# A change to a kernel

A Trainium2 kernel in raw Bass. Each change is traced through the code before it is run; then its result is given, and at the end why.

## The inputs

From the reference program:

~~~python
kernel_name = 'mk_flamingo_gated_d2_seqx_r8_f6c735'
~~~

The reference program's inputs, by name, type and shape:

~~~text
x: float32 [32, 64, 256]
ctx_512: float32 [32, 64, 64]
g_xattn: float32 [2]
g_ffn: float32 [2]
L0_xattn_q_norm_w: float32 [256]
L0_xattn_k_norm_w: float32 [64]
L0_xattn_w_out: float32 [256, 256]
L0_ffn_router_scale: float32 [256]
L0_ffn_gate_w: float32 [256, 8]
L0_ffn_gate_up: float32 [8, 256, 512]
L0_ffn_down: float32 [8, 256, 256]
L0_ffn_per_expert_scale: float32 [8]
L1_xattn_Wq: float32 [2048, 256]
L1_xattn_w_kc_q: float32 [16, 128, 192]
L1_xattn_w_kc_kv: float32 [16, 128, 64]
L1_xattn_W_qr: float32 [16, 192, 64]
L1_xattn_W_kr: float32 [16, 64, 64]
L1_xattn_Wo: float32 [256, 2048]
L1_ffn_gate_w: float32 [256, 768]
L1_ffn_up_w: float32 [256, 768]
L1_ffn_down_w: float32 [768, 256]
L1_ffn_gate_scale: float32 [768]
L1_ffn_up_scale: float32 [768]
L1_ffn_down_scale: float32 [256]
~~~

## The kernel

This version passes the check below. Parts that the changes do not touch are left out, as marked.

~~~python
import concourse.bass as bass
from concourse import mybir
from contextlib import ExitStack
FP32 = mybir.dt.float32
F32R = mybir.dt.float32r
BF16 = mybir.dt.bfloat16
I32 = mybir.dt.int32
U32 = mybir.dt.uint32
ALU = mybir.AluOpType
ACT = mybir.ActivationFunctionType
AX = mybir.AxisListType
B, S, C, DCTX = 32, 64, 256, 64
P = 128
NT = B * S // P
NBLK, TPB = NT // 4, 4
BT = TPB * P
CT = C // P
H, HD, KVH = 16, 16, 4
NE, ED = 8, 256
KD, DCQ, R = 128, 192, 64
# ... lines 21 to 30 left out
class Link:
    def __init__(self, eng, sem, base=0):
        self.eng, self.sem, self.base, self.n = eng, sem, base, 0
    def __call__(self, ins):
        ins.then_inc(self.sem, 1)
        self.n += 1
        self.eng.wait_ge(self.sem, self.base + self.n)
def rsqrt(nc, link, y, v, tmp):
    link(nc.vector.tensor_scalar(tmp.bitcast(I32), v.bitcast(I32), 1, None, ALU.logical_shift_right))
    estimate = 0x5F3759DF - (3 << 23) - (1 << 31)
    link(nc.vector.tensor_scalar(y.bitcast(I32), tmp.bitcast(I32), -1.0, float(estimate), ALU.mult, ALU.add))
    for i in range(3):
        link(nc.vector.scalar_tensor_tensor(tmp, v, 4.0 ** (3 - i), y, ALU.mult, ALU.mult))
        link(nc.vector.tensor_tensor(tmp, tmp, y, ALU.mult))
        link(nc.vector.scalar_tensor_tensor(y, tmp, -3.0, y, ALU.add, ALU.mult))
def split_passes(hi, lo):
    return ((hi[0], hi[1]), (lo[0], hi[1]), (hi[0], lo[1]))
def ln_rstd(nc, g, link, second_eps=None):
    bn, mean, var, d = g["bn"], g["mean"][:], g["var"][:], g["ta"][:, 0]
    link(nc.vector.tensor_tensor(d, bn[:, :, 1], bn[:, :, 4], ALU.subtract))
    link(nc.vector.tensor_tensor(var, bn[:, :, 2], bn[:, :, 5], ALU.add))
    nc.vector.tensor_tensor(mean, bn[:, :, 1], bn[:, :, 4], ALU.add)
# ... lines 53 to 55 left out
    link(nc.vector.scalar_tensor_tensor(var, d, 0.25, var, ALU.mult, ALU.add))
    v = g["ta"]
    if second_eps is None:
        link(nc.vector.tensor_scalar(v[:, 0], var, LN_EPS, None, ALU.add))
        rsqrt(nc, link, g["r"][:, 0], v[:, 0], g["tb"][:, 0])
    else:
        nc.vector.tensor_scalar(v[:, 0], var, LN_EPS, None, ALU.add)
        link(nc.vector.tensor_scalar(v[:, 1], var, 1.0 + second_eps, LN_EPS * second_eps, ALU.mult, ALU.add))
        rsqrt(nc, link, g["r"][:], v[:], g["tb"][:])
        link(nc.vector.tensor_tensor(v[:, 0], v[:, 0], g["r"][:, 0], ALU.mult))
        link(nc.vector.tensor_tensor(g["r2"][:], v[:, 0], g["r"][:, 1], ALU.mult))
def stack_kernel(nc, a, out):
    top = ExitStack()
    def scope(stack, phase=""):
        def sb(name, shape, dt=FP32):
            return stack.enter_context(nc.sbuf_tensor(phase + name, shape, dt))
        def pb(name, shape, dt=FP32):
            return stack.enter_context(nc.psum_tensor(phase + name, shape, dt))
        def sem(name):
            return stack.enter_context(nc.semaphore(phase + name))
        return sb, pb, sem
    with top:
        sb, _, _ = scope(top)
        g = {
            "x": sb("x_res", [P, NT, C]),
            "const": sb("const", [P, C_MASK]),
            "kvr": sb("kv_roped_dup", [P, B, DCTX]),
            "mhi": sb("m_hi", [P, CT, H * DCTX], F32R),
# ... lines 84 to 91 stand in the diff
            "dsg": sb("ffn_down_scale", [P, C]),
            "bn": sb("bn_stats", [P, NT, 6]),
            "mean": sb("mean", [P, NT]),
            "var": sb("variance", [P, NT]),
            "r": sb("rstd", [P, 2, NT]),
            "r2": sb("second_rstd", [P, NT]),
            "ta": sb("small_a", [P, 2, NT]),
            "tb": sb("small_b", [P, 2, NT]),
        }
        with ExitStack() as es:
            sbm, _, _ = scope(es)
            g["whi"] = sbm("moe_hi", [P, NE, 1536], F32R)
            g["wlo"] = sbm("moe_lo", [P, NE, 1536], F32R)
            with ExitStack() as es0:
# ... lines 106 to 108 left out
                g["kr"] = sb0("k_roped", [P, NT, DCTX])
# ... lines 110 to 124 left out
def setup_phase(nc, a, g, sb, pb, sem):
    ident = g["const"][:, C_ID:C_ID + P]
    ctx = sb("ctx_tok", [P, NT, DCTX])
    kn = sb("k_normed", [P, NT, DCTX])
    rk = sb("k_rstd", [P, NT])
    ms = sb("k_mean_sq", [P, NT])
    tmp = sb("newton", [P, NT])
    kt1 = sb("k_cos", [P, NT, DCTX])
    kt2 = sb("k_sin", [P, NT, DCTX])
# ... lines 134 to 140 left out
    gw = sb("router_w", [P, CT, NE])
    rsc = sb("router_scale", [P, CT])
    mask = sb("mask", [P, 512])
    ps_w = pb("ps_woutT", [P, 512])
# ... lines 145 to 148 left out
    with nc.Block() as block:
# ... lines 150 to 158 left out
        def _(act):
# ... lines 160 to 170 left out
            act.dma_start(gw[:], a["L0_ffn_gate_w"].rearrange("(t p) e -> p t e", p=P)).then_inc(s_small, 16)
# ... lines 172 to 180 left out
            act.activation(g["woutT"][:], ps_w[:], ACT.Copy)
# ... lines 182 to 184 left out
        def _(pe):
            pe.wait_ge(s_const, 16)
            pe.wait_ge(s_wo, 4 * 16)
            for g2 in range(2):
                for ot in range(2):
                    last = nc.tensor.transpose(ps_w[:, (2 * g2 + ot) * P:(2 * g2 + ot + 1) * P],
                                               wout[:, ot, g2 * P:(g2 + 1) * P], ident)
            last.then_inc(s_wt, 1)
        @block.vector
        def _(dve):
            link = Link(dve, s_v)
            dve.wait_ge(s_ctx, 16)
            link(nc.vector.tensor_tensor(kn[:], ctx[:], ctx[:], ALU.mult))
            link(nc.vector.tensor_reduce(ms[:], kn[:], AX.X, ALU.add))
            link(nc.vector.tensor_scalar(ms[:], ms[:], 1.0 / DCTX, RMS_EPS, ALU.mult, ALU.add))
# ... lines 200 to 203 left out
            for w, nh, cw, sw in ((qw, H, g["cqw"], g["sqw"]), (kw, KVH, ckw, skw)):
# ... lines 205 to 209 left out
            nc.vector.tensor_tensor(kt1[:], kn[:], bc(ckw[:], 1, NT), ALU.mult)
            k4, s4 = (v.rearrange("p t (h d) -> p t h d", d=HD) for v in (kn[:], kt2[:]))
            w4 = bc(skw[:].rearrange("p (h d) -> p h d", d=HD), 1, NT)
            nc.vector.tensor_tensor(s4[:, :, :, 0:8], k4[:, :, :, 8:16], w4[:, :, :, 0:8], ALU.mult)
            link(nc.vector.tensor_tensor(s4[:, :, :, 8:16], k4[:, :, :, 0:8], w4[:, :, :, 8:16], ALU.mult))
            link(nc.vector.tensor_tensor(g["kr"][:], kt1[:], kt2[:], ALU.add))
            nc.vector.tensor_copy(g["identb"][:], ident)
# ... lines 217 to 222 left out
            dve.wait_ge(s_small, 8 * 16)
            link(last)
            for t in range(CT):
                nc.vector.tensor_scalar(gw[:, t], gw[:, t], rsc[:, t:t + 1], float(C) ** -0.5,
# ... lines 227 to 234 stand in the diff
            ln_rstd(nc, g, link, RMS_EPS)
        @block.gpsimd
        def _(pool):
            link = Link(pool, s_g)
# ... lines 239 to 242 left out
            link(nc.gpsimd.tensor_tensor(g["kvr"][:, :, 0:32], g["ctxdup"][:, :, 32:64], bc(sin1[:, 0:32], 1, B), ALU.mult))
            link(nc.gpsimd.tensor_tensor(g["kvr"][:, :, 32:64], g["ctxdup"][:, :, 0:32], bc(sin1[:, 32:64], 1, B), ALU.mult))
            link(nc.gpsimd.tensor_tensor(g["kvr"][:], kv1[:], g["kvr"][:], ALU.add))
def attn0_phase(nc, a, g, sb, pb, sem):
    ident = g["const"][:, C_ID:C_ID + P]
    VW = HD + 1
    HH = H // 2
# ... lines 250 to 255 left out
    kbd = sb("k_blockdiag", [P, 4, 4, S])
    pr_ = sb("probs", [P, H, S])
    pT = sb("probsT", [P, H // 2, P])
    vbd = sb("v_blockdiag", [P, 2, KVH, 2 * VW])
    on = sb("heads_out", [P, H, HD])
    oT = sb("heads_outT", [P, 2, P])
    mx = sb("score_max", [P, H])
    rec = sb("sum_recip", [P, H])
    stage = sb("moe_stage", [P, 1536])
    ps_s = pb("ps_scores", [P, 2, 512])
    ps_pT = pb("ps_probsT", [P, H // 2, P])
    ps_qk = pb("ps_qkT", [P, 4, P])
    ps_o = pb("ps_heads", [P, 512])
    ps_oT = pb("ps_headsT", [P, 512])
    ps_y = pb("ps_y", [P, 512])
    pso = ps_o[:, 0:H * VW]
# ... lines 272 to 278 left out
    with nc.Block() as block:
        @block.sync
        def _(sp):
# ... lines 282 to 289 left out
            with sp.Fori(1, NE) as e:
# ... lines 291 to 293 left out
        def _(pool):
# ... lines 295 to 300 left out
            def repeat_k(t, first=False):
                if not first:
# ... lines 303 to 305 left out
            def values(t, first=False):
                if not first:
                    pool.wait_ge(s_pv, t)
                dst = vbd[:].rearrange("p b g (h w) -> p (b g) h w", w=VW)[:, :, :, 0:HD]
                src = g["ctxdup"][:, bass.ds(2 * t, 2), :].rearrange("p b (g d) -> p (b g) d", d=HD)
                nc.gpsimd.tensor_tensor(dst, bc(src, 2, 2), bc(bc(half, 1, 2 * KVH), 3, HD), ALU.mult).then_inc(s_vb, 1)
            def expert(e):
                pool.wait_ge(s_whi, e + 1)
                nc.gpsimd.tensor_tensor(g["wlo"][:, e, :], stage[:], g["whi"][:, e, :].bitcast(FP32),
                                        ALU.subtract).then_inc(s_wlo, 1)
            ones = vbd[:].rearrange("p b g (h w) -> p (b g) h w", w=VW)[:, :, :, HD]
            nc.gpsimd.tensor_copy(ones, bc(half, 1, 2 * KVH)).then_inc(s_v0, 1)
            repeat_k(0, first=True)
# ... lines 319 to 321 left out
            def step(t, first=False):
                repeat_k(t + 2)
                rotate(t + 2)
                values(t, first)
            step(0, first=True)
# ... lines 327 to 336 left out
        def _(dve):
            def rope_norm(t):
                nc.vector.tensor_scalar(qn[:], g["x"][:, t, :], g["mean"][:, bass.ds(t, 1)], g["r"][:, 1, bass.ds(t, 1)],
                                        ALU.subtract, ALU.mult).then_inc(s_qn, 1)
                dve.wait_ge(s_qn, t + 1)
                nc.vector.tensor_tensor(qc[:], qn[:], g["cqw"][:], ALU.mult).then_inc(s_qc, 1)
            def rope_sum(t, first=False):
                dve.wait_ge(s_qc, t + 1)
                dve.wait_ge(s_rot, 2 * (t + 1))
                if not first:
                    dve.wait_ge(s_qkT, t)
                nc.vector.tensor_tensor(qr[:], qc[:], qs[:], ALU.add).then_inc(s_qr, 1)
            def shift(t, j):
# ... lines 350 to 353 left out
                hs = slice(HH * j, HH * (j + 1))
                sv = ps_s[:, j].rearrange("p (h k) -> p h k", k=S)
                nc.vector.tensor_reduce(mx[:, hs], sv, AX.X, ALU.max).then_inc(s_mx, 1)
                dve.wait_ge(s_mx, n)
                nc.vector.tensor_tensor(pr_[:, hs], sv, bc(mx[:, hs], 2, S), ALU.subtract).then_inc(s_sh, 1)
# ... lines 359 to 364 left out
            def residual(t):
                dve.wait_ge(s_y, t + 1)
                nc.vector.scalar_tensor_tensor(g["x"][:, t, :], ps_y[:, 0:C], g["tg"][:, 0:1], g["x"][:, t, :],
                                               ALU.mult, ALU.add).then_inc(s_x, 1)
# ... lines 369 to 395 left out
        def _(act):
# ... lines 397 to 408 left out
            def probsT(t):
                act.wait_ge(s_pT, t + 1)
                nc.scalar.activation(pT[:], ps_pT[:], ACT.Copy).then_inc(s_pTe, 1)
            def headsT(t):
                act.wait_ge(s_oT, t + 1)
                nc.scalar.activation(oT[:], ps_oT[:, 0:2 * P], ACT.Copy).then_inc(s_oTe, 1)
            def expert(e):
                act.wait_ge(s_wl, 32 * (e + 1))
                nc.scalar.activation(g["whi"][:, e, :], stage[:], ACT.Copy).then_inc(s_whi, 1)
            def step(t, first=False, scores=True, keys=True):
# ... lines 419 to 421 left out
                if scores:
# ... lines 423 to 430 left out
            step(0, first=True)
# ... lines 432 to 439 left out
            step(15, scores=False, keys=False)
            headsT(15)
        @block.tensor
        def _(pe):
            def qkT(t):
# ... lines 445 to 447 left out
                for c in range(2):
                    nc.tensor.transpose(ps_qk[:, c], qr[:, c * P:(c + 1) * P], ident)
                for c in range(2):
                    last = nc.tensor.transpose(ps_qk[:, 2 + c], kr[:, c * P:(c + 1) * P], ident)
                last.then_inc(s_qkT, 1)
            def scores(t):
                pe.wait_ge(s_qkE, t + 1)
                for g2 in range(2):
                    nc.tensor.matmul(ps_s[:, g2], g["identb"][:], g["maskb"][:], start=True, stop=False,
                                     skip_group_check=True)
                    for b2 in range(2):
                        for ct in range(2):
                            o = ct * 256
                            last = nc.tensor.matmul(ps_s[64 * b2:64 * b2 + 64, g2, o:o + 256],
                                                    qT[64 * g2:64 * g2 + 64, ct, 64 * b2:64 * b2 + 64],
                                                    kbd[64 * g2:64 * g2 + 64, 2 * ct + b2],
                                                    start=False, stop=True, skip_group_check=True)
                    last.then_inc(s_sc, 1)
            def probsT(t):
                pe.wait_ge(s_pr, 2 * t + 2)
                for q in range(H // 2):
                    last = nc.tensor.transpose(ps_pT[:, q], pr_[:, 2 * q:2 * q + 2].rearrange("p h k -> p (h k)"), ident)
                last.then_inc(s_pT, 1)
            def heads(t):
                pe.wait_ge(s_pTe, t + 1)
                pe.wait_ge(s_vb, t + 1)
                for b2 in range(2):
                    for q in range(H // 2):
                        kvh = 2 * ((q // 2) % 2) + q // 4
                        last = nc.tensor.matmul(pso[64 * b2:64 * b2 + 64, q * 2 * VW:(q + 1) * 2 * VW],
                                                pT[:, q, 64 * b2:64 * b2 + 64], vbd[:, b2, kvh],
                                                start=True, stop=True)
                last.then_inc(s_pv, 1)
            def headsT(t):
                pe.wait_ge(s_on, t + 1)
                ov = on[:].rearrange("p (c h) d -> p c (h d)", c=2)
                for c in range(2):
                    last = nc.tensor.transpose(ps_oT[:, c * P:(c + 1) * P], ov[:, c], ident)
# ... lines 486 to 491 left out
            def step(t, first=False, next_scores=True, keys=True):
                probsT(t)
                if not first:
                    headsT(t - 1)
                if next_scores:
                    scores(t + 1)
                if not first:
# ... lines 499 to 504 left out
            scores(0)
            qkT(1)
            step(0, first=True)
            with pe.Fori(1, NT - 2) as t:
                step(t)
            step(NT - 2, keys=False)
            step(NT - 1, next_scores=False, keys=False)
            headsT(NT - 1)
            project(NT - 1)
def moe_phase(nc, a, g, sb, pb, sem):
    ident = g["const"][:, C_ID:C_ID + P]
    y = sb("y", [P, TPB, C])
    yhi = sb("yT_hi", [P, CT, BT], F32R)
    ylo = sb("yT_lo", [P, CT, BT], F32R)
    gl = sb("gelu", [P, 2, BT])
    ac = sb("act", [P, 2, BT])
    ahi = sb("act_hi", [P, 2, 2, BT], F32R)
    alo = sb("act_lo", [P, 2, 2, BT], F32R)
    lg = sb("logits", [P, TPB, NE])
    pb_ = sb("router_probs", [P, TPB, NE])
# ... lines 525 to 530 left out
    c0 = sb("comb0", [P, TPB, NE])
    c1 = sb("comb1", [P, TPB, NE])
    comb = sb("comb", [P, TPB, NE])
# ... lines 534 to 545 left out
    ps_g = [pb(f"ps_gate{f}", [P, BT]) for f in range(2)]
    ps_u = [pb(f"ps_up{f}", [P, BT]) for f in range(2)]
    ps_t = pb("ps_yT", [P, CT, BT])
    ps_d = pb("ps_down", [P, TPB, C])
    s_v = sem("dve_step")
    s_yn, s_yt, s_yh, s_yl = sem("y_normed"), sem("y_transposed"), sem("y_hi"), sem("y_lo")
    s_lg, s_rx, s_re = sem("logits_ready"), sem("router_shifted"), sem("router_exp")
    s_gu, s_gl, s_ac, s_ah, s_al = sem("gate_up_ready"), sem("gelu_ready"), sem("act_ready"), sem("act_hi"), sem("act_lo")
# ... lines 554 to 560 stand in the diff
        @block.sync
        def _(sp):
            def load(gr):
                hs = bass.ds(GH * gr, GH)
                hk = bass.ds(KD * GH * gr, KD * GH)
                sp.dma_start(wkcq[:], a["L1_xattn_w_kc_q"][hs].rearrange("h k q -> k h q")).then_inc(s_wl, 16)
                for t in range(2):
                    src = a["L1_xattn_W_qr"][hs, 96 * t:96 * t + 96, :].rearrange("h q r -> q h r")
                    sp.dma_start(wqr[:, t], src).then_inc(s_wl, 16)
                sp.dma_start(wkr[:], a["L1_xattn_W_kr"][hs].rearrange("h d r -> d h r")).then_inc(s_wl, 16)
                src = a["L1_xattn_Wq"].rearrange("(h k) c -> k h c", k=KD)[:, hs, :]
                sp.dma_start(wq[:], src).then_inc(s_wl, 16)
                sp.dma_start(wkv[:], a["L1_xattn_w_kc_kv"][hs].rearrange("h k d -> k h d")).then_inc(s_wl, 16)
                src = a["L1_xattn_Wo"].rearrange("(t o) n -> o t n", o=P)[:, :, hk]
                sp.dma_start(wo[:], src).then_inc(s_wl, 16)
# ... lines 576 to 580 left out
        def _(dve):
            def normed(k):
                for u in range(TPB):
                    t = TPB * k + u
                    nc.vector.tensor_scalar(y[:, u], g["x"][:, t, :], g["mean"][:, bass.ds(t, 1)], g["r"][:, 0, bass.ds(t, 1)],
                                            ALU.subtract, ALU.mult).then_inc(s_yn, 1)
            def low(k):
                dve.wait_ge(s_yh, k + 1)
                nc.vector.tensor_tensor(ylo[:], ps_t[:], yhi[:].bitcast(FP32), ALU.subtract).then_inc(s_yl, 1)
            def shift(k):
# ... lines 591 to 601 stand in the diff
                link(nc.vector.tensor_tensor(pb_[:], pb_[:], bc(m4[:], 2, NE), ALU.mult))
                dve.sem_inc(s_pw, 1)
                for u in range(TPB):
                    last = nc.vector.max(top8[:, u], pb_[:, u])
                link(last)
                link(nc.vector.tensor_tensor(s4[:], top8[:, :, 0], top8[:, :, 1], ALU.add))
# ... lines 608 to 613 left out
                link(nc.vector.reciprocal(m4[:], s4[:]))
                link(nc.vector.tensor_tensor(tw[:], top8[:, :, 0:2], bc(m4[:], 2, 2), ALU.mult))
                iota = bc(g["const"][:, C_IOTA:C_IOTA + NE], 1, TPB)
                for c, j in ((c0, 0), (c1, 1)):
# ... lines 618 to 624 stand in the diff
            def mix(k, e):
                for u in range(TPB):
                    t = TPB * k + u
                    if u % 2 == 0:
                        dve.wait_ge(s_dn, 2 * NE * k + (2 * e + u // 2 + 1))
                    if e:
                        dve.wait_ge(s_mix, TPB * NE * k + (TPB * (e - 1) + u + 1))
                    nc.vector.scalar_tensor_tensor(g["x"][:, t, :], ps_d[:, u], comb[:, u, e:e + 1], g["x"][:, t, :],
                                                   ALU.mult, ALU.add).then_inc(s_mix, 1)
            def statistics(k):
                for u in range(TPB):
                    t = TPB * k + u
                    dve.wait_ge(s_mix, TPB * NE * k + (TPB * (NE - 1) + u + 1))
                    nc.vector.bn_stats(g["bn"][:, t, :], g["x"][:, t, :])
            def products(k, e):
                n = MT * k + (e + 1)
                if e == 0:
                    dve.wait_ge(s_mt, n)
                    nc.vector.tensor_copy(kcqT, ps_t[0:96].rearrange("p t (h k) -> p t h k", h=GH)).then_inc(s_me, 1)
                elif e == 1:
                    dve.wait_ge(s_mt, n)
                    nc.vector.tensor_copy(a1T[:], ps_t[:, 0, 0:2 * KD].rearrange("p (h k) -> p h k", h=2)).then_inc(s_me, 1)
                elif e == 3:
                    dve.wait_ge(s_mt, n)
                    nc.vector.tensor_copy(a2[:], ps_t[:, :, 0:2 * DCTX].rearrange("p h (q d) -> p h q d", q=2)).then_inc(s_me, 1)
                elif e == 4:
                    dve.wait_ge(s_me, ME * k + 6)
                    nc.vector.tensor_tensor(g["mlo"][:, :, bass.ds(k * 256, 256)], ps_t[:, 0].rearrange("p (t n) -> p t n", t=CT),
                                            g["mhi"][:, :, bass.ds(k * 256, 256)].bitcast(FP32),
                                            ALU.subtract).then_inc(s_me, 1)
            def act_(k, e, f):
                m = 2 * NE * k + (2 * e + f + 1)
                if not isinstance(m, int):
                    m = dve.snap(m)
                dve.wait_ge(s_gl, m)
                nc.vector.tensor_tensor(ac[:, f], gl[:, f], ps_u[f][:], ALU.mult).then_inc(s_ac, 1)
                dve.wait_ge(s_ah, m)
                nc.vector.tensor_tensor(alo[:, e % 2, f], ac[:, f], ahi[:, e % 2, f].bitcast(FP32),
                                        ALU.subtract).then_inc(s_al, 1)
            def block_(k, last=False):
                for e in range(NE - 1):
                    act_(k, e + 1, 0)
                    act_(k, e + 1, 1)
                    if e == NE - 2 and not last:
# ... lines 669 to 673 left out
                if last:
                    mix(k, NE - 1)
                else:
                    shift(k + 1)
                    act_(k + 1, 0, 0)
                    router(k + 1)
                    act_(k + 1, 0, 1)
                    mix(k, NE - 1)
                statistics(k)
                if not last:
                    weights(k + 1)
# ... lines 685 to 694 stand in the diff
            block_(NBLK - 1, last=True)
        @block.scalar
        def _(act):
            def high(k):
                act.wait_ge(s_yt, k + 1)
                nc.scalar.activation(yhi[:], ps_t[:], ACT.Copy).then_inc(s_yh, 1)
            def router(k):
                act.wait_ge(s_rx, k + 1)
                nc.scalar.activation(pb_[:], lg[:], ACT.Exp).then_inc(s_re, 1)
            def products(k, e):
                n = MT * k + (e + 1)
                if e == 1:
                    act.wait_ge(s_mt, n)
                    nc.scalar.activation(krT[:], ps_t[:, 1, 0:2 * DCTX], ACT.Copy).then_inc(s_me, 1)
                elif e == 2:
                    act.wait_ge(s_mt, n)
                    nc.scalar.activation(woT, ps_t[:].rearrange("p t (h c) -> p (t h) c", h=2), ACT.Copy).then_inc(s_me, 1)
                elif e == 4:
                    act.wait_ge(s_mt, n)
                    nc.scalar.activation(g["pm"][:, bass.ds(k * 2, 2), :], ps_t[:, 1].rearrange("p (t n) -> p t n", t=2), ACT.Copy)
                    nc.scalar.activation(g["mhi"][:, :, bass.ds(k * 256, 256)], ps_t[:, 0].rearrange("p (t n) -> p t n", t=CT),
                                         ACT.Copy).then_inc(s_me, 1)
            def act_(k, e):
                for f in range(2):
                    m = 2 * NE * k + (2 * e + f + 1)
                    if not isinstance(m, int):
                        m = act.snap(m)
                    act.wait_ge(s_gu, m)
                    nc.scalar.activation(gl[:, f], ps_g[f][:], ACT.Gelu).then_inc(s_gl, 1)
                    act.wait_ge(s_ac, m)
                    nc.scalar.activation(ahi[:, e % 2, f], ac[:, f], ACT.Copy).then_inc(s_ah, 1)
            def block_(k, last=False):
                for e in range(NE - 1):
                    act_(k, e + 1)
                    products(k, e)
                if not last:
                    high(k + 1)
# ... lines 732 to 739 stand in the diff
        @block.tensor
        def _(pe):
            whi, wlo = g["whi"], g["wlo"]
            def yT(k):
                for u in range(TPB):
                    pe.wait_ge(s_yn, TPB * k + (u + 1))
                    for c in range(CT):
                        last = nc.tensor.transpose(ps_t[:, c, u * P:(u + 1) * P], y[:, u, c * P:(c + 1) * P], ident)
                last.then_inc(s_yt, 1)
# ... lines 749 to 759 stand in the diff
                    if not first:
                        pe.wait_ge(s_ac, 2 * NE * k + 2 * (e - 1) + (f + 1))
                    for ps, o in ((ps_g[f], f * P), (ps_u[f], ED + f * P)):
                        for j, (w, yy) in enumerate(split_passes((whi, yhi), (wlo, ylo))):
                            for c in range(CT):
                                last = nc.tensor.matmul(ps[:], w[:, e, c * 512 + o:c * 512 + o + P], yy[:, c],
                                                        start=(j + c == 0), stop=(j == 2 and c == 1))
                    last.then_inc(s_gu, 1)
            def down(k, e, first=False):
                pe.wait_ge(s_al, 2 * NE * k + 2 * (e + 1))
                for u in range(TPB):
                    if not first and u % 2 == 0:
                        pe.wait_ge(s_mix, TPB * NE * k + TPB * (e - 1) + (u + 2))
                    for j, (w, aa) in enumerate(split_passes((whi, ahi), (wlo, alo))):
# ... lines 774 to 776 left out
                                                    start=(j + f == 0), stop=(j == 2 and f == 1))
                    if u % 2:
                        last.then_inc(s_dn, 1)
            def products(k, e):
# ... lines 781 to 786 stand in the diff
                                                       wkcq[:, h, 96 * t:96 * t + 96], ident)
                elif e == 1:
                    pe.wait_ge(s_me, ME * k + 1)
                    for h, pr, h2 in heads:
                        for t in range(2):
                            nc.tensor.matmul(ps_t[64 * h2:64 * h2 + 64, 0, pr * KD:(pr + 1) * KD],
                                                    wqr[:, t, h], kcqT[:, t, h], start=(t == 0), stop=(t == 1))
                    for pr in range(2):
                        last = nc.tensor.transpose(ps_t[:, 1, pr * DCTX:(pr + 1) * DCTX],
                                                   wkr[:, 2 * pr:2 * pr + 2, :].rearrange("p h r -> p (h r)"),
                                                   ident[0:DCTX, 0:DCTX])
                elif e == 2:
                    pe.wait_ge(s_me, ME * k + 3)
                    for h in range(GH):
                        for ot in range(2):
                            o = (h % 2) * C + ot * P
                            last = nc.tensor.transpose(ps_t[:, h // 2, o:o + P], wo[:, ot, h * KD:(h + 1) * KD], ident)
                elif e == 3:
                    pe.wait_ge(s_me, ME * k + 4)
                    for h, pr, h2 in sorted(heads, key=lambda v: v[2]):
                        last = nc.tensor.matmul(ps_t[:, h2, pr * DCTX:(pr + 1) * DCTX], a1T[64 * h2:64 * h2 + 64, pr],
                                                krT[64 * h2:64 * h2 + 64, pr], start=True, stop=True)
                elif e == 4:
                    pe.wait_ge(s_me, ME * k + 5)
                    for h, pr, h2 in heads:
                        nc.tensor.matmul(ps_t[64 * h2:64 * h2 + 64, 1, pr * C:(pr + 1) * C], wkv[:, h], woT[:, h],
                                         start=True, stop=True)
                    for ct in range(CT):
                        for h, pr, h2 in heads:
                            o = (ct * GH + h) * DCTX
                            last = nc.tensor.matmul(ps_t[:, 0, o:o + DCTX], wq[:, h, ct * P:(ct + 1) * P], a2[:, h2, pr],
# ... lines 818 to 821 left out
            def block_(k, first=False, last=False):
                for e in range(NE):
                    if e + 1 < NE:
                        up(k, e + 1)
                        products(k, e)
                    elif not last:
                        logits(k + 1)
                        up(k + 1, 0)
                    if e == NE - 2 and not last:
                        pe.wait_ge(s_me, ME * (k + 1))
# ... lines 832 to 839 stand in the diff
            block_(NBLK - 1, last=True)
def attn1_phase(nc, a, g, sb, pb, sem):
    ident = g["const"][:, C_ID:C_ID + P]
    NP = H // 2
    HH = H // 2
# ... lines 845 to 853 stand in the diff
    mx = sb("score_max", [P, H])
    sm = sb("prob_sum", [P, H])
    rec = sb("sum_recip", [P, H])
    raw = sb("ffn_raw", [P, 3 * 1536])
    QN = 3 * 1536 // NBLK
    p2 = sb("power_of_two", [P, QN])
    rnd = sb("rounded", [P, QN])
    ps_s = pb("ps_scores", [P, 2, 512])
# ... lines 862 to 872 stand in the diff
                                   sem("ctx_in_sbuf"), sem("y_ready"))
    s_x, s_yf = sem("x_updated"), sem("y_bank_free")
    QSTEPS = 6
    with nc.Block() as block:
        @block.sync
        def _(sp):
            for j, (name, t) in enumerate((("L1_ffn_gate_w", 2), ("L1_ffn_up_w", 2), ("L1_ffn_down_w", 6))):
# ... lines 880 to 882 left out
        def _(pool):
            half = g["const"][:, C_HALF:C_HALF + 2]
            def keys(t, u, first=False):
                if not first:
                    pool.wait_ge(s_c, t - (TPB - 1))
# ... lines 888 to 893 stand in the diff
                for u in range(TPB):
                    keys(TPB * k + u, u)
        @block.vector
        def _(dve):
            def const_or_snap(n):
                return n if isinstance(n, int) else dve.snap(n)
            def normed(k):
                for u in range(TPB):
                    t = TPB * k + u
                    nc.vector.tensor_scalar(y[:, u], g["x"][:, t, :], g["mean"][:, bass.ds(t, 1)], g["r"][:, 0, bass.ds(t, 1)],
                                            ALU.subtract, ALU.mult).then_inc(s_yn, 1)
            def low(k):
                dve.wait_ge(s_yh, k + 1)
                nc.vector.tensor_tensor(ylo[:], ps_c[:], yhi[:].bitcast(FP32), ALU.subtract).then_inc(s_yl, 1)
            def ffn_weights(k):
                link = Link(dve, s_q8, k * QSTEPS)
# ... lines 910 to 912 left out
                link(nc.vector.tensor_tensor(rnd[:], w, p2[:], ALU.add))
                link(nc.vector.tensor_tensor(rnd[:], rnd[:], p2[:], ALU.subtract))
                link(nc.vector.tensor_scalar(p2[:], rnd[:], OVERFLOW, 0.0, ALU.mult, ALU.mult))
                link(nc.vector.tensor_tensor(g["wq8"][:, bass.ds(k * QN, QN)], rnd[:], p2[:], ALU.add))
                assert link.n == QSTEPS
            def shift(t, j):
                n = const_or_snap(2 * t + (j + 1))
                hs = slice(HH * j, HH * (j + 1))
                sv = ps_s[:, j].rearrange("p (h k) -> p h k", k=S)
# ... lines 922 to 924 left out
                nc.vector.tensor_tensor(z[:, hs], sv, bc(mx[:, hs], 2, S), ALU.subtract).then_inc(s_sh, 1)
            def normalise(t, j):
                n = const_or_snap(2 * t + (j + 1))
                hs = slice(HH * j, HH * (j + 1))
                dve.wait_ge(s_ex, n)
                nc.vector.tensor_reduce(sm[:, hs], z[:, hs], AX.X, ALU.add).then_inc(s_sum, 1)
# ... lines 931 to 933 left out
                nc.vector.tensor_tensor(z[:, hs], z[:, hs], bc(rec[:, hs], 2, S), ALU.mult).then_inc(s_pr, 1)
            def residual(t):
                n = const_or_snap(t + 1)
                dve.wait_ge(s_y, n)
                nc.vector.scalar_tensor_tensor(g["x"][:, t, :], ps_y[:, 0:C], g["tg"][:, 1:2], g["x"][:, t, :],
                                               ALU.mult, ALU.add).then_inc(s_x, 1)
# ... lines 940 to 951 left out
                            normalise(t + 1, j)
                    residual(t)
                    if u == 1 and not last:
                        normed(k + 1)
# ... lines 956 to 961 stand in the diff
            for j in range(2):
                shift(0, j)
                normalise(0, j)
            with dve.Fori(0, NBLK - 1) as k:
# ... lines 966 to 968 left out
        def _(act):
            def high(k):
                act.wait_ge(s_yt, k + 1)
                nc.scalar.activation(yhi[:], ps_c[:], ACT.Copy).then_inc(s_yh, 1)
# ... lines 973 to 982 stand in the diff
            def exps(t, j):
                act.wait_ge(s_sh, 2 * t + (j + 1))
                hs = slice(HH * j, HH * (j + 1))
                nc.scalar.activation(z[:, hs], z[:, hs], ACT.Exp).then_inc(s_ex, 1)
            def ctxT(t):
                act.wait_ge(s_c, t + 1)
                nc.scalar.activation(cT[:].rearrange("p q b s -> p b q s"), ps_c[:].rearrange("p b (q s) -> p b q s", q=NP),
                                     ACT.Copy).then_inc(s_ce, 1)
            def block_(k, last=False):
                for u in range(TPB):
# ... lines 993 to 995 left out
                    if u == 2 and not last:
                        high(k + 1)
                    if u == 3 and not last:
                        queries(k + 1)
# ... lines 1000 to 1015 stand in the diff
        @block.tensor
        def _(pe):
            def yT(k):
                for u in range(TPB):
                    pe.wait_ge(s_yn, TPB * k + (u + 1))
                    for c in range(CT):
                        last = nc.tensor.transpose(ps_c[:, c, u * P:(u + 1) * P], y[:, u, c * P:(c + 1) * P], ident)
                last.then_inc(s_yt, 1)
            def queries(k):
                for p in range(NP):
                    if p >= 2:
                        pe.wait_ge(s_qe, NP * k + (p - 1))
                    for j, (w, yy) in enumerate(split_passes((g["mhi"], yhi), (g["mlo"], ylo))):
                        for c in range(CT):
# ... lines 1030 to 1046 stand in the diff
                for p in range(NP):
                    last = nc.tensor.transpose(ps_pT[:, p], z[:, 2 * p:2 * p + 2].rearrange("p h k -> p (h k)"), ident)
                last.then_inc(s_pT, 1)
            def ctxT(t, u):
                pe.wait_ge(s_pTe, t + 1)
                for b2 in range(2):
                    last = nc.tensor.matmul(ps_c[:, b2], kvbd[u][:, b2], pT[:, :, 64 * b2:64 * b2 + 64],
                                            start=True, stop=True)
                last.then_inc(s_c, 1)
            def project(t):
                pe.wait_ge(s_ce, t + 1)
                pe.wait_ge(s_yf, t + 1)
                for p in range(NP):
                    last = nc.tensor.matmul(ps_y[:, 0:C], cT[:, p].rearrange("p b s -> p (b s)"), g["pm"][:, p],
                                            start=(p == 0), stop=(p == NP - 1))
                last.then_inc(s_y, 1)
            def block_(k, last=False):
                for u in range(TPB):
                    t = TPB * k + u
                    more = not (last and u == TPB - 1)
                    un = (u + 1) % TPB
                    probsT(t)
                    if u == 2 and not last:
                        yT(k + 1)
                    if u == 3 and not last:
# ... lines 1072 to 1096 stand in the diff
def ffn_phase(nc, a, g, out, sb, pb, sem):
    ident = g["const"][:, C_ID:C_ID + P]
    wg, wu, wd = (g["wq8"][:, j * 1536:(j + 1) * 1536] for j in range(3))
    y = sb("y", [P, TPB, C])
    yhi = sb("yT_hi", [P, CT, BT], F32R)
    ylo = sb("yT_lo", [P, CT, BT], F32R)
    sg = sb("silu", [P, 2, BT])
    ac = sb("act", [P, 2, BT])
    ahi = sb("act_hi", [P, FT, BT], F32R)
    alo = sb("act_lo", [P, FT, BT], F32R)
    ot = sb("scaled", [P, TPB, C])
    ps_g = [pb(f"ps_gate{f}", [P, BT]) for f in range(2)]
    ps_u = [pb(f"ps_up{f}", [P, BT]) for f in range(2)]
    ps_t = pb("ps_yT", [P, CT, BT])
    ps_d = pb("ps_down", [P, TPB, C])
    s_v = sem("dve_step")
    s_yn, s_yt, s_yh, s_yl = sem("y_normed"), sem("y_transposed"), sem("y_hi"), sem("y_lo")
    s_gu, s_sg, s_ac, s_ah, s_al = sem("gate_up_ready"), sem("silu_ready"), sem("act_ready"), sem("act_hi"), sem("act_lo")
    s_dn, s_sc, s_x, s_out = sem("down_ready"), sem("scaled"), sem("x_final"), sem("stored")
    with nc.Block() as block:
        @block.sync
        def _(sp):
            ov = out.rearrange("(t b) s c -> t (b s) c", b=2)
            with sp.Fori(0, NT) as t:
                sp.wait_ge(s_x, t + 1)
                sp.dma_start(ov[bass.ds(t, 1)].rearrange("t p c -> (t p) c"), g["x"][:, t, :]).then_inc(s_out, 16)
            sp.wait_ge(s_out, 16 * NT)
        @block.vector
        def _(dve):
            def normed(k):
                for u in range(TPB):
                    t = TPB * k + u
                    nc.vector.tensor_scalar(y[:, u], g["x"][:, t, :], g["mean"][:, bass.ds(t, 1)], g["r"][:, 0, bass.ds(t, 1)],
                                            ALU.subtract, ALU.mult).then_inc(s_yn, 1)
            def low(k):
                dve.wait_ge(s_yh, k + 1)
                nc.vector.tensor_tensor(ylo[:], ps_t[:], yhi[:].bitcast(FP32), ALU.subtract).then_inc(s_yl, 1)
            def block_(k, last=False):
                for f in range(FT):
# ... lines 1136 to 1140 left out
                    nc.vector.tensor_tensor(alo[:, f], ac[:, f % 2], ahi[:, f].bitcast(FP32), ALU.subtract).then_inc(s_al, 1)
# ... lines 1142 to 1150 left out
                for u in range(TPB):
                    t = TPB * k + u
                    dve.wait_ge(s_sc, TPB * k + (u + 1))
                    nc.vector.tensor_tensor(g["x"][:, t, :], g["x"][:, t, :], ot[:, u], ALU.add).then_inc(s_x, 1)
            ln_rstd(nc, g, Link(dve, s_v))
# ... lines 1156 to 1161 left out
        def _(act):
            def high(k):
                act.wait_ge(s_yt, k + 1)
                nc.scalar.activation(yhi[:], ps_t[:], ACT.Copy).then_inc(s_yh, 1)
            def block_(k, last=False):
                for f in range(FT):
# ... lines 1168 to 1171 left out
                    nc.scalar.activation(ahi[:, f], ac[:, f % 2], ACT.Copy).then_inc(s_ah, 1)
# ... lines 1173 to 1179 left out
        def _(pe):
            def yT(k):
                for u in range(TPB):
                    pe.wait_ge(s_yn, TPB * k + (u + 1))
                    for c in range(CT):
                        last = nc.tensor.transpose(ps_t[:, c, u * P:(u + 1) * P], y[:, u, c * P:(c + 1) * P], ident)
                last.then_inc(s_yt, 1)
            def block_(k, last=False):
                for f in range(FT):
                    if f >= 2:
                        pe.wait_ge(s_ac, FT * k + (f - 1))
                    if f == 0:
                        pe.wait_ge(s_yl, k + 1)
                    for ps, w in ((ps_g[f % 2], wg), (ps_u[f % 2], wu)):
                        for j, yy in enumerate((yhi, ylo)):
                            for c in range(CT):
                                last_ = nc.tensor.matmul(ps[:], w[:, c * FI + f * P:c * FI + (f + 1) * P], yy[:, c],
# ... lines 1197 to 1201 left out
                for u in range(TPB):
                    for f in range(FT):
                        for j, aa in enumerate((ahi, alo)):
# ... lines 1205 to 1217 left out
def constants():
# ... lines 1219 to 1222 left out
    causal = np.arange(S)[None, :] > (p % S)[:, None]
    c[:, C_MASK:C_MASK + 512] = np.tile(np.where(causal, np.float32(-1e30), np.float32(0)), (1, 8))
    c[p, C_NSEL + (p // HD) % 4] = 1
    c[p, C_HALF + p // S] = 1
    pos = np.arange(S, dtype=np.float32)
# ... lines 1228 to 1252 left out
~~~

## The check

Each version is built for the chip and then run in the instruction-level simulator with its race detector on. The run must end, and the outputs must be finite and agree with the reference within bounds. A version can fail by a data race, a semaphore race, a deadlock, NaN or inf, wrong values, a read of memory that it has not written, or a refusal by the build. The simulator fills memory that was never written with NaN and refuses most reads of bytes that still belong to an earlier tile.

## Change 1, to the kernel above

~~~diff
--- before.py
+++ after.py
@@ -84,8 +84,7 @@
             "mlo": sb("m_lo", [P, CT, H * DCTX], F32R),
             "pm": sb("p_out", [P, H // 2, C]),
             "tg": sb("tanh_gates", [P, 4]),
-            "gwhi": sb("router_hi", [P, CT, NE], F32R),
-            "gwlo": sb("router_lo", [P, CT, NE], F32R),
+            "gws": sb("router_hi_lo", [P, CT, 2, NE], F32R),
             "pes": sb("expert_scale", [P, NE]),
             "fgs": sb("ffn_gate_scale", [P, FT]),
             "fus": sb("ffn_up_scale", [P, FT]),
@@ -227,8 +226,9 @@
                                         ALU.mult, ALU.mult).then_inc(s_v, 1)
             link.n += CT
             dve.wait_ge(s_v, link.n)
-            link(nc.vector.tensor_copy(g["gwhi"][:], gw[:]))
-            nc.vector.tensor_tensor(g["gwlo"][:], gw[:], g["gwhi"][:].bitcast(FP32), ALU.subtract)
+            hi, lo = g["gws"][:, :, 0], g["gws"][:, :, 1]
+            link(nc.vector.tensor_copy(hi, gw[:]))
+            nc.vector.tensor_tensor(lo, gw[:], hi.bitcast(FP32), ALU.subtract)
             dve.wait_ge(s_tg, 1)
             nc.vector.tensor_scalar(g["pes"][:], g["pes"][:], g["tg"][:, 2:3], None, ALU.mult)
             nc.vector.tensor_scalar(g["dsg"][:], g["dsg"][:], g["tg"][:, 3:4], None, ALU.mult)
@@ -554,7 +554,7 @@
     s_dn, s_mix = sem("down_ready"), sem("mixed")
     s_rt, s_pw, s_wl = sem("router_step"), sem("router_wait"), sem("weights_loaded")
     s_mt, s_me = sem("products_ready"), sem("products_read")
-    STEPS = 18
+    STEPS = 20
     LOADS = 7
     MT, ME = 5, 7
     with nc.Block() as block:
@@ -591,11 +591,14 @@
                 link = Link(dve, s_rt, k * STEPS)
                 r2 = bc(g["r2"][:, bass.ds(TPB * k, TPB)], 2, NE)
                 dve.wait_ge(s_lg, k + 1)
-                link(nc.vector.tensor_tensor(lg[:], ps_t[:, 0, 0:TPB * NE].rearrange("p (u e) -> p u e", e=NE), r2, ALU.mult))
+                lv = ps_t[:, 0, 0:TPB * 2 * NE].rearrange("p (u j e) -> p j u e", j=2, e=NE)
+                link(nc.vector.tensor_tensor(c1[:], lv[:, 0], r2, ALU.mult))
+                link(nc.vector.tensor_tensor(lg[:], lv[:, 1], r2, ALU.mult))
+                link(nc.vector.tensor_tensor(lg[:], lg[:], c1[:], ALU.add))
                 link(nc.vector.tensor_reduce(m4[:], lg[:], AX.X, ALU.max))
                 nc.vector.tensor_tensor(lg[:], lg[:], bc(m4[:], 2, NE), ALU.subtract).then_inc(s_rx, 1)
             def router(k):
-                link = Link(dve, s_rt, k * STEPS + 2)
+                link = Link(dve, s_rt, k * STEPS + 4)
                 dve.wait_ge(s_re, k + 1)
                 link(nc.vector.tensor_reduce(s4[:], pb_[:], AX.X, ALU.add))
                 link(nc.vector.reciprocal(m4[:], s4[:]))
@@ -618,7 +621,7 @@
                     link(nc.vector.tensor_tensor(c[:], iota, bc(ixf[:, :, j], 2, NE), ALU.is_equal))
                     link(nc.vector.tensor_tensor(c[:], c[:], bc(tw[:, :, j], 2, NE), ALU.mult))
                 link(nc.vector.tensor_tensor(c0[:], c0[:], c1[:], ALU.add))
-                assert link.n == STEPS - 3, link.n
+                assert link.n == STEPS - 5, link.n
             def weights(k):
                 nc.vector.tensor_tensor(comb[:], c0[:], bc(g["pes"][:], 1, TPB), ALU.mult).then_inc(s_rt, 1)
                 dve.wait_ge(s_rt, STEPS * (k + 1))
@@ -685,10 +688,10 @@
             ln_rstd(nc, g, Link(dve, s_v), ROUTER_EPS)
             normed(0)
             low(0)
+            act_(0, 0, 0)
+            act_(0, 0, 1)
             shift(0)
-            act_(0, 0, 0)
             router(0)
-            act_(0, 0, 1)
             weights(0)
             with dve.Fori(0, NBLK - 1) as k:
                 block_(k)
@@ -732,8 +735,8 @@
                     router(k + 1)
                     act_(k + 1, 0)
             high(0)
+            act_(0, 0)
             router(0)
-            act_(0, 0)
             with act.Fori(0, NBLK - 1) as k:
                 block_(k)
             block_(NBLK - 1, last=True)
@@ -749,11 +752,11 @@
             def logits(k):
                 pe.wait_ge(s_yl, k + 1)
                 for u in range(TPB):
-                    parts = [(yy, ww) for yy in (yhi, ylo) for ww in (g["gwhi"], g["gwlo"])]
-                    for j, (yy, ww) in enumerate(parts):
+                    for j, yy in enumerate((yhi, ylo)):
                         for c in range(CT):
-                            last = nc.tensor.matmul(ps_t[:, 0, u * NE:(u + 1) * NE], yy[:, c, u * P:(u + 1) * P], ww[:, c],
-                                                    start=(j + c == 0), stop=(j == 3 and c == 1))
+                            last = nc.tensor.matmul(ps_t[:, 0, u * 2 * NE:(u + 1) * 2 * NE], yy[:, c, u * P:(u + 1) * P],
+                                                    g["gws"][:, c].rearrange("p j e -> p (j e)"),
+                                                    start=(j + c == 0), stop=(j + c == 2))
                 last.then_inc(s_lg, 1)
             def up(k, e, first=False):
                 for f in range(2):
@@ -781,6 +784,7 @@
                 heads = [(h, h // 2, h % 2) for h in range(GH)]
                 if e == 0:
                     pe.wait_ge(s_wl, 16 * LOADS * (k + 1))
+                    pe.wait_ge(s_rt, STEPS * k + 2)
                     for t in range(2):
                         for h in range(GH):
                             last = nc.tensor.transpose(ps_t[0:96, t, h * KD:(h + 1) * KD],
@@ -832,8 +836,9 @@
                         yT(k + 1)
                     down(k, e, first and e == 0)
             yT(0)
+            pe.wait_ge(s_yl, 1)
+            up(0, 0, first=True)
             logits(0)
-            up(0, 0, first=True)
             block_(0, first=True)
             with pe.Fori(1, NBLK - 1) as k:
                 block_(k)
@@ -845,9 +850,9 @@
     y = sb("y", [P, TPB, C])
     yhi = sb("yT_hi", [P, CT, BT], F32R)
     ylo = sb("yT_lo", [P, CT, BT], F32R)
-    qt = sb("q_tilT", [P, NP, BT])
+    qt = sb("q_tilT_blockdiag", [P, H, TPB, 2, S])
     kvbd = [sb(f"kv_blockdiag{u}", [P, 2, P]) for u in range(TPB)]
-    kvbT = sb("kv_blockdiagT", [P, 2, P])
+    kvT = sb("kvT", [P, NT, S])
     z = sb("probs", [P, H, S])
     pT = sb("probsT", [P, NP, P])
     cT = sb("ctxT", [P, NP, 2, S])
@@ -862,11 +867,10 @@
     ps_pT = pb("ps_probsT", [P, NP, P])
     ps_c = pb("ps_ctxT", [P, 2, 512])
     ps_y = pb("ps_y", [P, 512])
-    ps_k = pb("ps_kvT", [P, 512])
     s_v, s_raw, s_q8 = sem("dve_step"), sem("raw_loaded"), sem("fp8_step")
     s_yn, s_yt, s_yh, s_yl = sem("y_normed"), sem("y_transposed"), sem("y_hi"), sem("y_lo")
     s_q, s_qe = sem("q_ready"), sem("q_in_sbuf")
-    s_kb, s_kT, s_kTe = sem("kv_ready"), sem("kv_transposed"), sem("kvT_in_sbuf")
+    s_kb, s_kT, s_kTe, s_q0 = sem("kv_ready"), sem("kv_transposed"), sem("kvT_in_sbuf"), sem("q_zeroed")
     s_sc, s_mx, s_sh, s_ex, s_sum, s_rec, s_pr = (sem("scores_ready"), sem("max_ready"), sem("scores_shifted"),
                                                   sem("exp_ready"), sem("sum_ready"), sem("recip_ready"), sem("probs_ready"))
     s_pT, s_pTe, s_c, s_ce, s_y = (sem("probs_transposed"), sem("probsT_in_sbuf"), sem("ctx_ready"),
@@ -888,6 +892,7 @@
                 src = g["kvr"][:, bass.ds(2 * t, 2), :]
                 nc.gpsimd.tensor_tensor(kvbd[u][:].rearrange("p b (h d) -> p b h d", h=2), bc(src, 2, 2),
                                         bc(bc(half, 1, 2), 3, DCTX), ALU.mult).then_inc(s_kb, 1)
+            nc.gpsimd.memset(qt[:, HH:H], 0.0).then_inc(s_q0, 1)
             for u in range(TPB):
                 keys(u, u, first=True)
             with pool.Fori(1, NBLK) as k:
@@ -956,6 +961,7 @@
             dve.sem_inc(s_yf, 1)
             ln_rstd(nc, g, Link(dve, s_v))
             normed(0)
+            nc.vector.memset(qt[:, 0:HH], 0.0).then_inc(s_q0, 1)
             low(0)
             dve.wait_ge(s_raw, 48)
             ffn_weights(0)
@@ -973,10 +979,11 @@
             def queries(k):
                 for p in range(NP):
                     act.wait_ge(s_q, NP * k + (p + 1))
-                    nc.scalar.activation(qt[:, p], ps_c[:, p % 2], ACT.Copy).then_inc(s_qe, 1)
-            def kvT(t):
-                act.wait_ge(s_kT, t + 1)
-                nc.scalar.activation(kvbT[:], ps_k[:, 0:2 * P], ACT.Copy).then_inc(s_kTe, 1)
+                    for h2 in range(2):
+                        for b in range(2):
+                            src = ps_c[64 * h2:64 * h2 + 64, p % 2].rearrange("p (u b s) -> p u b s", u=TPB, b=2)[:, :, b]
+                            last = nc.scalar.activation(qt[64 * b:64 * b + 64, 2 * p + h2, :, b], src, ACT.Copy)
+                    last.then_inc(s_qe, 1)
             def probsT(t):
                 act.wait_ge(s_pT, t + 1)
                 nc.scalar.activation(pT[:], ps_pT[:], ACT.Copy).then_inc(s_pTe, 1)
@@ -1000,16 +1007,15 @@
                     if more:
                         exps(t + 1, 0)
                     ctxT(t)
-                    if not (last and u >= 2):
-                        kvT(t + 2)
                     if more:
                         exps(t + 1, 1)
+            act.wait_ge(s_kT, 1)
+            nc.scalar.activation(kvT[:].rearrange("p (q t) s -> p q (t s)", q=NP), ps_pT[:], ACT.Copy).then_inc(s_kTe, 1)
             high(0)
+            act.wait_ge(s_q0, 2)
             queries(0)
-            kvT(0)
             exps(0, 0)
             exps(0, 1)
-            kvT(1)
             with act.Fori(0, NBLK - 1) as k:
                 block_(k)
             block_(NBLK - 1, last=True)
@@ -1030,17 +1036,11 @@
                             last = nc.tensor.matmul(ps_c[:, p % 2], w[:, c, p * P:(p + 1) * P], yy[:, c],
                                                     start=(j + c == 0), stop=(j == 2 and c == 1))
                     last.then_inc(s_q, 1)
-            def kvT(t, u):
-                pe.wait_ge(s_kb, t + 1)
-                for b2 in range(2):
-                    last = nc.tensor.transpose(ps_k[:, b2 * P:(b2 + 1) * P], kvbd[u][:, b2], ident)
-                last.then_inc(s_kT, 1)
-            def scores(u, j):
-                for p in range(4 * j, 4 * j + 4):
-                    for b2 in range(2):
-                        c = u * P + 64 * b2
-                        last = nc.tensor.matmul(ps_s[64 * b2:64 * b2 + 64, j, (p % 4) * P:(p % 4 + 1) * P],
-                                                qt[:, p, c:c + 64], kvbT[:, b2], start=True, stop=True)
+            def scores(t, u, j):
+                for h in range(HH * j, HH * (j + 1)):
+                    last = nc.tensor.matmul(ps_s[:, j, (h % HH) * S:(h % HH + 1) * S],
+                                            qt[:, h, u].rearrange("p b s -> p (b s)"), kvT[:, t],
+                                            start=True, stop=True)
                 last.then_inc(s_sc, 1)
             def probsT(t):
                 pe.wait_ge(s_pr, 2 * t + 2)
@@ -1072,25 +1072,24 @@
                         queries(k + 1)
                         pe.wait_ge(s_qe, NP * (k + 2))
                     if more:
-                        pe.wait_ge(s_kTe, t + 2)
-                        scores(un, 0)
+                        scores(t + 1, un, 0)
                     if u == 2 and not last:
                         pe.wait_ge(s_yl, k + 2)
                     ctxT(t, u)
                     if more:
-                        scores(un, 1)
-                    if not (last and u >= 2):
-                        kvT(t + 2, (u + 2) % TPB)
+                        scores(t + 1, un, 1)
                     project(t)
+            for t in range(NT):
+                last = nc.tensor.transpose(ps_pT[:, t // 2, (t % 2) * S:(t % 2 + 1) * S],
+                                           g["kvr"][0:S, 2 * t:2 * t + 2].rearrange("p b d -> p (b d)"), ident[0:S, 0:S])
+            last.then_inc(s_kT, 1)
             yT(0)
             pe.wait_ge(s_yl, 1)
             queries(0)
-            kvT(0, 0)
             pe.wait_ge(s_kTe, 1)
             pe.wait_ge(s_qe, NP)
-            scores(0, 0)
-            scores(0, 1)
-            kvT(1, 1)
+            scores(0, 0, 0)
+            scores(0, 0, 1)
             with pe.Fori(0, NBLK - 1) as k:
                 block_(k)
             block_(NBLK - 1, last=True)
~~~

### Trace

1. The hunks, in order.
   - `gwhi` and `gwlo` merge into `gws` [P, CT, 2, NE] F32R; setup writes the views `hi` and `lo`.
   - MoE: `STEPS` goes from 18 to 20. `shift` reads two column sets of `ps_t` bank 0, using `c1` as scratch; `router` base +4; its assertion becomes `STEPS - 5`.
   - MoE start order: DVE and ACT run `act_(0, 0)` before `shift`/`router`; PE runs `up(0, 0)` before `logits(0)`.
   - `logits` issues 16-column matmuls; `products` e == 0 gains a wait on `s_rt`.
   - attn1 buffers: `qt` becomes [P, 16, 4, 2, 64]; `kvbT` gives way to `kvT` [P, 16, 64]; `ps_k` goes; `s_q0` is added.
   - attn1 engines: Pool and DVE memset halves of `qt`; ACT scatters queries into `qt`; the per-tile `kvT` on ACT and PE is removed; `scores` runs per head; 16 transposes into `ps_pT` precede the loop.

2. `gws`. `g["gws"][:, :, 0]` is [P, 2, 8], matching `gw`. `hi` is linked before `lo` reads it. The moving operand `g["gws"][:, c]` flattens to 16 contiguous columns, hi then lo. No printed line still names `gwhi` or `gwlo`.

3. Does the logits accumulation start and stop correctly? (j, c) runs over (0,0), (0,1), (1,0), (1,1), with sums 0, 1, 1, 2: one start and one stop. Each u uses columns 16u to 16u+15, and u groups run one after another. The Trainium skill's PSUM page states that a start clears only bits, not data, over the bank, so finished groups keep their sums. `lv` unpacks (u j e); hi and lo parts are added, giving the same four products as before.

4. Step counts. `shift` links c1, lg, the add and the max: 4. `router` was 15 links (old 18 - 3) and is still 15 (20 - 5). `weights` adds 1, giving 20. The base k*20 + 4 matches.

5. Could `products(0, 0)` overwrite `ps_t` before `shift(0)` reads it, now that `act_(0, 0)` comes first? `pe.wait_ge(s_rt, STEPS * k + 2)` is 2 for k = 0, reached after both PSUM reads. For k = 1 it is 22: 20 from block 0, plus two reads. That wait holds the transposes back.

6. Start-up deadlock. PE runs `yT(0)`, waits `s_yl` 1, then `up(0, 0)` and `logits(0)`. ACT's `act_(0, 0)` needs `s_gu` 1 and 2, then `s_ac`; DVE's `act_` needs `s_gl` and `s_ah`. Then `shift(0)` needs `s_lg` 1, already issued, and ACT's `router(0)` needs `s_rx`. PE's `up(0, 1)` needs `s_ac` 1 and 2, which precede `shift`. Every wait has an earlier producer.

7. `c1` as scratch: its last reader, `c0 = c0 + c1`, is linked on DVE before the next `shift`; `weights` reads only `c0`.

8. attn1 layout. `qt` is 32768 B per partition against 16384, and `kvT` is 4096 B against 1024. The total cannot be formed from the printed lines, but `whi` and `wlo` (49152 B each) sit in a nested scope, and `ps_k` frees a bank. Rows 64*h2 of `ps_c[:, p % 2]` are head 2p + h2; its 512 tokens split (u b s). The copy lands on partitions 64b of `qt[.., 2p + h2, :, b]`, [64, 4, 64] on both sides. With the off-diagonal half zero, `qt[:, h, u]` as stationary [128, 128] times `kvT[:, t]` [128, 64] gives [tokens, keys] for head h at column (h % 8)*64, the old place.

9. `kvT` source: `kvr[0:64, 2t:2t+2]` is [64 keys, 128]; transposed it is [128, 64] at `ps_pT[:, t // 2, (t % 2)*64]`. The copy view (q t) matches. PE waits `s_kTe` 1 before `scores`, so later `probsT` writes to `ps_pT` follow ACT's read.

10. Are the zeroes in place before use? Pool and DVE each add 1 to `s_q0`; ACT waits for 2 before `queries(0)`, and PE reads `qt` after `s_qe` 8. Both increments are needed, so no partial value satisfies the wait.

11. Reuse of `qt`: at u = 3 `queries(k + 1)` on PE follows all `scores` of block k, issued through u = 2. The TensorE page says matmuls complete in program order, so `s_q` implies those reads are done.

12. Waits that went with the removed blocks. The old PE `kvT` held `pe.wait_ge(s_kb, t + 1)`, and ran at least one step ahead of `ctxT(t, u)`. `ctxT` reads `kvbd[u][:, b2]`, which Pool writes in `keys` with `.then_inc(s_kb, 1)`. Does anything else order that read after that write?

13. The new `ctxT` has only `pe.wait_ge(s_pTe, t + 1)`. `s_pTe` comes from ACT's copy of `ps_pT`, which rests on `s_pT`, `s_pr`, the softmax on DVE and ACT, then `scores`. Those use `qt` and `kvT`, now built from `kvr` rather than from `kvbd`. The PE body is visible throughout, and no line waits on `s_kb`.

14. Is there an indirect edge? The only Pool signal on the path is `s_q0`, from the memset issued before `keys(0, 0)`; it says nothing of later Pool instructions. In the other direction `pool.wait_ge(s_c, t - (TPB - 1))` orders the overwrite after an older read, not the new read after the write. For t = 0, `ctxT(0, 0)` reads `kvbd[0]` with no order against `keys(0, 0)`. For t = 4, Pool rewrites `kvbd[0]` after `s_c` 1, and `ctxT(4, 0)` again reads it unordered. At t = 15 the case is the same with `kvbd[3]`. Some DVE and ACT lines are left out; none printed uses `s_kb`.

15. Timing: Pool's four first `keys` follow one memset, while `ctxT(0)` comes after queries, scores and softmax. The bytes have probably arrived, so values may well be right; the unordered pair itself remains for the race detector.

16. Ranking. The MoE changes close with the `s_rt` wait, and the layout arithmetic closes. The missing `s_kb` wait is present on every schedule. An unwritten read of `kvbd` would need Pool to be very late, which is less likely. The forecast is a data race on `kvbd` between Pool and PE in attn1.

Verdict before the run: it fails with a data race (chance of passing: 5 in 100).

### Result

The version failed with a data race.

~~~text
RaceCondition: Single-core race (core 0)
READ(attn1_kv_blockdiag0) without proper synchronization with prior op WRITE(attn1_kv_blockdiag0) which is Pool instruction #84, but this READ is only synchronized with Pool instructions through #83.
Prior Instruction I-3558 :  PL TensorTensor out=[dt.float32@attn1_kv_blockdiag0_set:[[256, 128], [1, 256]]] in=[dt.float32@kv_roped_dup_set:[[2048, 128], [64, 2], [0, 2], [1, 64]], dt.float32@const_set+300:[[302, 128], [0, 2], [1, 2], [0, 64]]] op=AluOpType.mult  update:S[attn1_kv_ready]++1
Current Instruction I-4419 :  PE Matmult wait:S[attn1_probsT_in_sbuf]>=R[PE_tmp_4402] out=[dt.float32@attn1_ps_ctxT_set:[[1024, 128], [1, 512]]] in=[dt.float32@attn1_probsT_set:[[1024, 128], [128, 8], [1, 64]], dt.float32@attn1_kv_blockdiag0_set:[[256, 128], [1, 128]]] start_tensor_calc=True stop_tensor_calc=True tile_size=(128, 128) tile_position=(0, 0) 
~~~

## Trying a fix

Steps 12 to 14 found it: PE I-4419 reads `kv_blockdiag0`, written by Pool #84, the first `keys`; #83 is likely the memset behind `s_q0`. A repair can have PE wait on `s_kb` for tile t; `ctxT(t, u)`, the sole reader, covers every tile.

~~~diff
--- before.py
+++ after.py
@@ -1049,4 +1049,5 @@
                 last.then_inc(s_pT, 1)
             def ctxT(t, u):
+                pe.wait_ge(s_kb, t + 1)
                 pe.wait_ge(s_pTe, t + 1)
                 for b2 in range(2):
~~~

Pool raises `s_kb` once per tile in order, so t + 1 covers the write that `ctxT(t, u)` reads. No cycle arises: `keys(t)` waits only for `s_c` at t - 3, from an earlier `ctxT`, and the first four wait for nothing. No buffer or count changes. The remaining risk is a second fault hidden behind this one, in the scattered `qt` copies, the values or the rest of attn1; the traced order of those parts closes. Chance of passing: 90 in 100.

The patched version passed the check.

The pass confirms that the added `s_kb` wait orders each `ctxT` read of `kvbd[u]` after its write, and that no further fault hid behind it in this check; the patched version was not run on a chip. It cures the fault. The whole change stays, including the direct build of `kvT` from `kvr`. The wait need not stand in `ctxT`, nor on PE itself: any wait that orders `keys` for tile t before `ctxT(t, u)`, directly or through an engine that PE then waits for, would do. The remaining hunks passed together, so none is proven alone.

## Why change 1 failed

The deciding rule is from the Trainium skill's page "Trainium Architecture — The Big Picture": engines run in parallel and synchronize only through semaphores. Before the change, PE's `kvT` waited on `s_kb` for a tile ahead of `ctxT` on that tile, and the later read was ordered by the same wait. The change removes that wait with `kvT`, and nothing else on the path orders the read after the write.

A chip could therefore read stale or unwritten bytes if Pool ran late; how likely that is was not tested.

The trace in hindsight. The forecast of a data race was right. Steps 12 to 14 decided it, and they hold.

The patched version passes, which settles in this check the questions of steps 5, 6, 8 and 10 on `s_rt`, the start order, the `qt` layout and `s_q0`. The space total in step 8 rested on left-out lines and is settled by the build. Step 15's view that the bytes have probably arrived is a timing guess, which no run on a chip tested.

To carry over. When a change removes a step, list the waits it held and check whether any later access, on that engine or on one that it signals, relied on them; here it was the read of `kvbd` in `ctxT`.
